# A change to a kernel

A Trainium2 kernel in Tile for eight cores. Each change is traced through the code before it is run; then its result is given, and at the end why.

## The inputs

From the reference program:

~~~python
kernel_name = 'mk_xattn_ffn_d1_seqx_r8_4cc2b4'
~~~

The reference program's inputs, by name, type and shape, before any split over the cores:

~~~text
x: bfloat16 [64, 128, 128]
ctx_1024: bfloat16 [64, 77, 128]
L0_xattn_W_ih: bfloat16 [512, 256]
L0_xattn_W_hh: bfloat16 [512, 128]
L0_xattn_b_ih: bfloat16 [512]
L0_xattn_b_hh: bfloat16 [512]
L0_xattn_Wq: bfloat16 [128, 128]
L0_xattn_Wout: bfloat16 [128, 256]
L0_xattn_b_out: bfloat16 [128]
L0_ffn_gate_w: bfloat16 [8, 128]
L0_ffn_gate_b: bfloat16 [8]
L0_ffn_expert_w: bfloat16 [8, 128, 128]
L0_ffn_expert_b: bfloat16 [8, 128]
~~~

## The kernel

This version passes the check below. Parts that the changes do not touch are left out, as marked.

~~~python
from concourse import bass, mybir
from concourse.masks import make_identity
BF = mybir.dt.bfloat16
F32 = mybir.dt.float32
I32 = mybir.dt.int32
U32 = mybir.dt.uint32
AF = mybir.ActivationFunctionType
OP = mybir.AluOpType
AX = mybir.AxisListType
ET = mybir.EngineType
NCORE = 8
B = 8
T = 128
D = 128
S = 77
NE = 8
NS = 2
NB = B // NS
NK = 4
HT = T // 2
IBLK = 42
RB = 7
GIDX = (1, 0, 2, 3)
SCORE_LIMIT = 64.0
PERIOD = 2574
LAG = 1470
# ... lines 27 to 31 left out
def kernel(tc, ins, outs):
    nc = tc.nc
    x, ctx = ins["x"], ins["ctx_1024"]
    wih, whh = ins["L0_xattn_W_ih"], ins["L0_xattn_W_hh"]
    bih, bhh = ins["L0_xattn_b_ih"], ins["L0_xattn_b_hh"]
    wq, wout, bout = ins["L0_xattn_Wq"], ins["L0_xattn_Wout"], ins["L0_xattn_b_out"]
    gw, gb = ins["L0_ffn_gate_w"], ins["L0_ffn_gate_b"]
    ew, eb = ins["L0_ffn_expert_w"], ins["L0_ffn_expert_b"]
    out = outs[0]
    with tc.sbuf_pool(name="const", bufs=1) as cp:
        x_tok = cp.tile([128, NK, 2, D], BF, name="x_tok")
        ctx_tok = cp.tile([S, B, D], BF, name="ctx_tok")
        wih_n = cp.tile([128, 4, 256], BF, name="wih_n")
        whh_n = cp.tile([128, 4, 128], BF, name="whh_n")
        wq_n = cp.tile([128, 128], BF, name="wq_n")
        wout_n = cp.tile([128, 256], BF, name="wout_n")
# ... lines 48 to 54 stand in the diff
        xr = x.rearrange("(k h) (t w) d -> h t k (w d)", h=2, w=2)
        xv = x_tok[:].rearrange("p k w d -> p k (w d)")
        nc.sync.dma_start(out=xv[0:64], in_=xr[0])
        nc.scalar.dma_start(out=xv[64:128], in_=xr[1])
        nc.sync.dma_start(out=wih_n[:], in_=wih.rearrange("(g p) k -> p g k", p=128))
        nc.scalar.dma_start(out=ctx_tok[:], in_=ctx.rearrange("b s c -> s b c"))
# ... lines 61 to 71 stand in the diff
        nc.vector.memset(ones_rows[:], 0.0)
        nc.vector.memset(ones_rows[0:2, :], 1.0)
        ones_w = cp.tile([128, IBLK * NB], BF, name="ones_w")
        nc.vector.memset(ones_w[:], 0.0)
        nc.vector.memset(ones_w[0:2, :], 1.0)
        ones = cp.tile([128, 128], BF, name="ones")
        nc.vector.memset(ones[:], 1.0)
        KT = cp.tile([128, B, 128], BF, name="KT")
        nc.gpsimd.memset(KT[:, :, S:], 0.0)
        V = cp.tile([128, B, 128], BF, name="V")
        nc.gpsimd.memset(V[64:128], 0.0)
        zones = cp.tile([128, 128], BF, name="zones")
        nc.vector.memset(zones[:], 0.0)
        nc.vector.memset(zones[:S, :], 1.0)
# ... lines 86 to 95 stand in the diff
        wx = cp.tile([128, 4, 128], BF, name="wx")
        wa = cp.tile([128, 4, 128], BF, name="wa")
        wh = cp.tile([128, 4, 128], BF, name="wh")
        woc = cp.tile([128, 128], BF, name="woc")
        woh = cp.tile([128, 128], BF, name="woh")
        ctxT = cp.tile([128, B, S], BF, name="ctxT")
        ewT = cp.tile([128, NE, 128], BF, name="ewT")
        gwT = cp.tile([128, NE], F32, name="gwT")
        attnT = cp.tile([128, NK, 2, 2, HT], BF, name="attnT")
        unsafe = cp.tile([1, 1], I32, name="unsafe")
        def ln_stats(src, tag):
            st = cp.tile([128, B, 6], F32, name="st" + tag)
            mv = cp.tile([128, B, 2], F32, name="mv" + tag)
            ve = cp.tile([128, B], F32, name="ve" + tag)
            rs = cp.tile([128, B], F32, name="rs" + tag)
            for q in range(2):
# ... lines 112 to 124 stand in the diff
            def mm(o, l, r, start=False):
# ... lines 126 to 205 stand in the diff
                TF = [cp.tile([128, NB], F32, name=f"TF{s}") for s in range(NS)]
                H = [cp.tile([128, NB], BF, name=f"H{s}") for s in range(NS)]
# ... lines 208 to 214 stand in the diff
                to = [TT[s][:, 2 * P:2 * P + 4 * NB].rearrange("p (j q) -> p j q", q=4)[:, :, 0] for s in range(NS)]
                aslot = [d1[s].rearrange("p (j q) -> p j q", q=4)[:, :, 2] for s in range(NS)]
                cflat = [SB[s][:, 4:8, :].rearrange("p a b -> p (a b)") for s in range(NS)]
                cst = [cflat[s].rearrange("p (j q) -> p j q", q=4)[:, :, 3] for s in range(NS)]
                ug = [UB[s][:, 0:2, :].rearrange("p a b -> p (a b)") for s in range(NS)]
                uv = [ug[s].rearrange("p (j q) -> p j q", q=2) for s in range(NS)]
                yf = [UB[s][:, 2:4, :].rearrange("p a b -> p (a b)") for s in range(NS)]
                yv = [yf[s].rearrange("p (k h q) -> p k h q", q=2, h=2)[:, :, :, 1] for s in range(NS)]
                for s in range(NS):
                    nc.gpsimd.memset(TT[s][:], 0.0)
                    nc.gpsimd.memset(RZ[s][:], 0.0)
                    v1 = d1[s].rearrange("p (j q) -> p j q", q=4)
                    v0 = d0[s].rearrange("p (j q) -> p j q", q=4)
                    nc.gpsimd.memset(v1[:, :, 1], 1.0)
                    nc.gpsimd.memset(v0[:, :, 1], 1.0)
                    nc.gpsimd.memset(v0[:, :, 3], 0.5)
                    nc.vector.memset(SB[s][:], 0.0)
                semA = [tc.alloc_semaphore(f"semA{s}") for s in range(NS)]
                semD = [tc.alloc_semaphore(f"semD{s}") for s in range(NS)]
                semP = [tc.alloc_semaphore(f"semP{s}") for s in range(NS)]
                semC = [tc.alloc_semaphore(f"semC{s}") for s in range(NS)]
                semY = [tc.alloc_semaphore(f"semY{s}") for s in range(NS)]
                cnt = {}
                def inc(ins, sem, key):
                    ins.then_inc(sem, 1)
                    cnt[id(sem)] = cnt.get(id(sem), 0) + 1
# ... lines 241 to 256 stand in the diff
                    return ap.rearrange("p (k h) -> p k h", h=2)
                def stage(name, s, t):
                    h = H[s]
                    A, Dv, Pe = semA[s], semD[s], semP[s]
                    key = (name, s, t)
                    if name == "PA":
                        if t:
                            i3 = gi(s, t)
                            a = attnT[:, 2 * s:2 * s + 2, (t - 1) % 2, :, (t - 1) // 2]
                            i = mm(two(GF[s][:, t, :]), wa[:, 1, :], a)
                            wt(i, A, ("A4", s, t - 1))
                            inc(i, Pe, ("PAF", s, t))
                            for k in range(3):
                                i = mm(two(i3[:, k, :]), wa[:, GIDX[1 + k], :], a)
                            inc(i, Pe, key)
                    elif name == "AF":
                        i = nc.scalar.activation(TF[s][:], GF[s][:, t, :], AF.Tanh, scale=0.5)
# ... lines 274 to 276 left out
                    elif name == "AI":
                        i = nc.scalar.activation(igo[s], gi(s, t), AF.Tanh, scale=0.5)
# ... lines 279 to 281 left out
                    elif name == "DA":
                        i = nc.vector.scalar_tensor_tensor(out=aslot[s], in0=TF[s][:], scalar=1.0, in1=cst[s], op0=OP.add, op1=OP.mult)
                        wt(i, A, ("AF", s, t))
                        inc(i, semC[s], key)
                    elif name == "DS":
                        i = nc.vector.tensor_tensor_scan(out=cflat[s], data0=d0[s], data1=d1[s], initial=0.0, op0=OP.mult, op1=OP.add)
                        i.wait_op(semC[s], 2 * (t + 1), "sem-ge")
                        inc(i, Dv, key)
                    elif name == "DM":
                        if t + IBLK < T:
                            nc.vector.memset(gi(s, t), 0.0)
                    elif name == "A2":
                        i = nc.scalar.activation(SB[s][:, 2, :], cst[s], AF.Tanh)
                        wt(i, Dv, ("DS", s, t))
                        inc(i, A, key)
                    elif name == "DH":
                        i = nc.vector.scalar_tensor_tensor(out=h[:], in0=to[s], scalar=1.0, in1=SB[s][:, 2, :], op0=OP.add, op1=OP.mult)
                        wt(i, A, ("A2", s, t))
                        inc(i, Dv, key)
                    elif name == "PK":
                        for j in range(NB):
                            i = mm(SB[s][:, 0, j:j + 1], KT[:, s * NB + j, :], h[:, j:j + 1], start=(j == 0))
                            if j == 0:
                                wt(i, Dv, ("DH", s, t))
                        inc(i, Pe, key)
                    elif name == "PW":
                        mm(uv[s][:, :, 1], woh[:], h[:], start=True)
                        if t + 1 < T:
                            i3 = gi(s, t + 1)
                            mm(GF[s][:, t + 1, :], wh[:, 1, :], h[:])
                            for k in range(3):
                                mm(i3[:, k, :], wh[:, GIDX[1 + k], :], h[:])
                    elif name == "AE":
                        i = nc.scalar.activation(EX[s][:], SB[s][:, 0, :], AF.Exp)
                        wt(i, Pe, ("PK", s, t))
                        inc(i, A, key)
                    elif name == "PZ":
                        i = mm(SB[s][:, 1, :], zones[:], EX[s][:])
                        wt(i, A, ("AE", s, t))
                        inc(i, Pe, ("PZZ", s, t))
                        for j in range(NB):
                            i = mm(uv[s][:, j, 0:1], V[:, s * NB + j, :], EX[s][:, j:j + 1])
                        inc(i, semY[s], key)
                    elif name == "DR":
                        i = nc.vector.reciprocal(out=RZ[s][:, :, 1], in_=SB[s][:, 1, :])
                        wt(i, Pe, ("PZZ", s, t))
                        inc(i, semY[s], key)
                    elif name == "DSC":
                        i = nc.vector.tensor_tensor_scan(out=yf[s], data0=RZ[s][:].rearrange("p a b -> p (a b)"), data1=ug[s],
                                                         initial=0.0, op0=OP.mult, op1=OP.add)
                        i.wait_op(semY[s], 2 * (t + 1), "sem-ge")
                        inc(i, Dv, key)
                    elif name == "A4":
# ... lines 335 to 363 stand in the diff
                hs = cp.tile([128, B], BF, name="hs")
                ats = cp.tile([128, B], BF, name="ats")
                cs = cp.tile([128, B], F32, name="cs")
                identf = cp.tile([128, 128], F32, name="identf")
                nc.vector.tensor_copy(identf[:], ident[:])
                nc.vector.memset(hs[:], 0.0)
                nc.vector.memset(ats[:], 0.0)
                nc.vector.memset(cs[:], 0.0)
                tg = cp.tile([128, 4, B], F32, name="tg")
                p1 = cp.tile([128, B], F32, name="p1")
                p2 = cp.tile([128, B], F32, name="p2")
                tcs = cp.tile([128, B], F32, name="tcs")
                scs = cp.tile([128, B], F32, name="scs")
                nm = cp.tile([B, 1], F32, name="nm")
                exs = cp.tile([B, S], F32, name="exs")
# ... lines 379 to 383 left out
                with tc.For_i(0, HT) as t2:
                    for w in range(2):
                        xt = cp.tile([128, B, 1], BF, name="xts")
                        nc.vector.tensor_copy(xt[:], xT[:].rearrange("p b (t w) -> p b t w", w=2)[:, :, bass.ds(t2, 1), w])
                        gp = rp.tile([128, 4, B], F32, name="rgp")
                        for k in range(4):
                            o = gp[:, k, :]
                            nc.tensor.matmul(o, wx[:, k, :], xt[:, :, 0], start=(k == 0), stop=False, skip_group_check=True)
                            nc.tensor.matmul(o, brow[:, k, :], ones_w[:, 0:B], start=False, stop=False, skip_group_check=True)
                            nc.tensor.matmul(o, wh[:, k, :], hs[:], start=False, stop=False, skip_group_check=True)
                            nc.tensor.matmul(o, wa[:, k, :], ats[:], start=False, stop=True, skip_group_check=True)
                        nc.scalar.activation(tg[:], gp[:], AF.Tanh, scale=0.5)
                        nc.vector.scalar_tensor_tensor(out=p1[:], in0=tg[:, 1, :], scalar=1.0, in1=cs[:], op0=OP.add, op1=OP.mult)
                        nc.vector.scalar_tensor_tensor(out=p2[:], in0=tg[:, 0, :], scalar=1.0, in1=tg[:, 2, :], op0=OP.add, op1=OP.mult)
                        nc.vector.tensor_add(p1[:], p1[:], p2[:])
                        nc.vector.tensor_scalar_mul(cs[:], p1[:], 0.5)
                        nc.scalar.activation(tcs[:], cs[:], AF.Tanh)
                        nc.vector.scalar_tensor_tensor(out=hs[:], in0=tg[:, 3, :], scalar=1.0, in1=tcs[:], op0=OP.add, op1=OP.mult)
                        scp = rp.tile([128, B], F32, name="scp")
                        for b in range(B):
                            nc.tensor.matmul(scp[:, b:b + 1], KT[:, b, :], hs[:, b:b + 1], start=(b == 0), stop=True, skip_group_check=True)
                        nc.vector.tensor_copy(scs[:], scp[:])
                        sct = rp.tile([B, 128], F32, name="sct")
                        nc.tensor.transpose(sct[:], scs[:], identf[:])
                        nc.vector.reduce_max(out=nm[:], in_=sct[:, 0:S], axis=AX.X)
                        nc.vector.tensor_scalar_mul(nm[:], nm[:], -1.0)
                        nc.scalar.activation(exs[:], sct[:, 0:S], AF.Exp, bias=nm[:, 0:1])
                        nc.vector.reduce_sum(out=zs[:], in_=exs[:], axis=AX.X)
                        nc.vector.reciprocal(out=rzs[:], in_=zs[:])
                        nc.vector.tensor_scalar_mul(als[:, 0:S], exs[:], rzs[:, 0:1])
                        alp = rp.tile([128, B], BF, name="alp")
                        nc.tensor.transpose(alp[:], als[:], ident[:B, :B])
                        nc.vector.tensor_copy(alT[:], alp[:])
                        yps = rp.tile([128, B], F32, name="yps")
                        nc.tensor.matmul(yps[:], woh[:], hs[:], start=True, stop=False, skip_group_check=True)
                        for b in range(B):
                            nc.tensor.matmul(yps[:, b:b + 1], V[:, b, :], alT[:, b:b + 1], start=False, stop=True, skip_group_check=True)
# ... lines 421 to 553 stand in the diff
                    cc.wait_inc(cc.sems[k], got[k], acquire=[every[k][:]])
# ... lines 555 to 557 stand in the diff
~~~

## The check

Each version is built for the chip and then run in the instruction-level simulator with its race detector on. The run must end, and the outputs must be finite and agree with the reference within bounds. A version can fail by a data race, a semaphore race, a deadlock, NaN or inf, wrong values, a read of memory that it has not written, or a refusal by the build. The simulator fills memory that was never written with NaN and refuses most reads of bytes that still belong to an earlier tile. Tile gives a tile its slot at its first write; tiles of one tag take their slots in the order in which the code first writes them, while other ready work may be reordered; a deadlock over slots is found when the kernel is built.

## Change 1, to the kernel above

~~~diff
--- before.py
+++ after.py
@@ -48,7 +48,8 @@
         brow = cp.tile([128, 4, 128], BF, name="brow")
         bo_row = cp.tile([128, 128], BF, name="bo_row")
         ew_n = cp.tile([128, NE, 128], BF, name="ew_n")
-        eb_row = cp.tile([128, NE * 128], BF, name="eb_row")
+        ebT = cp.tile([128, NE], BF, name="ebT")
+        ew_z = cp.tile([128, NE, 128], BF, name="ew_z")
         gw_n = cp.tile([NE, 128], BF, name="gw_n")
         gb_bc = cp.tile([128, NE], BF, name="gb_bc")
         warm = cp.tile([128, 1], F32, name="warm")
@@ -61,11 +62,11 @@
         nc.gpsimd.memset(brow[:], 0.0)
         nc.sync.dma_start(out=brow[0:1, :, :], in_=bih.rearrange("(o g n) -> o g n", o=1, g=4))
         nc.sync.dma_start(out=brow[1:2, :, :], in_=bhh.rearrange("(o g n) -> o g n", o=1, g=4))
-        nc.scalar.dma_start(out=wq_n[:], in_=wq[:, :])
+        nc.sync.dma_start(out=wq_n[:], in_=wq[:, :])
+        nc.sync.dma_start(out=wout_n[:], in_=wout[:, :])
         nc.sync.dma_start(out=whh_n[:], in_=whh.rearrange("(g p) k -> p g k", p=128))
-        nc.scalar.dma_start(out=wout_n[:], in_=wout[:, :])
         nc.vector.memset(warm[:], 0.0)
-        nc.scalar.activation(warm[:], warm[:], AF.Tanh)
+        nc.scalar.activation(warm[:], warm[:], AF.Exp)
         ident = cp.tile([128, 128], BF, name="ident")
         make_identity(nc, ident[:])
         ones_rows = cp.tile([128, 128], BF, name="ones_rows")
@@ -86,10 +87,8 @@
         half = cp.tile([128, B], F32, name="half")
         nc.vector.memset(half[:], -0.5)
         nc.gpsimd.memset(bo_row[:], 0.0)
-        nc.scalar.dma_start(out=bo_row[0:1, :], in_=bout.rearrange("(o n) -> o n", o=1))
-        nc.gpsimd.memset(eb_row[:], 0.0)
-        nc.scalar.dma_start(out=ew_n[:], in_=ew.rearrange("e o d -> o e d"))
-        nc.sync.dma_start(out=eb_row[0:1, :], in_=eb.rearrange("e o -> (e o)").rearrange("(o n) -> o n", o=1))
+        nc.sync.dma_start(out=bo_row[0:1, :], in_=bout.rearrange("(o n) -> o n", o=1))
+        nc.sync.dma_start(out=ew_n[:], in_=ew.rearrange("e o d -> o e d"))
         nc.sync.dma_start(out=gw_n[:], in_=gw[:, :])
         nc.sync.dma_start(out=gb_bc[:], in_=gb.rearrange("(o n) -> o n", o=1).to_broadcast((128, NE)))
         xT = cp.tile([128, B, T], BF, name="xT")
@@ -112,13 +111,16 @@
                 js = range(4 * q, 4 * q + 4)
                 cs = slice(4 * q, 4 * q + 4)
                 for j in js:
-                    nc.vector.bn_stats(out=st[:, j, :], in_=src[:, j, :])
+                    nc.vector.bn_stats(out=st[:, j, :], in_=src(j))
                 for j in js:
                     nc.vector.bn_aggr(out=mv[:, j, :], in_=st[:, j, :])
                 nc.vector.tensor_scalar_add(ve[:, cs], mv[:, cs, 1], 1e-5)
                 nc.gpsimd.tensor_tensor(out=rs[:, cs], in0=ve[:, cs], in1=half[:, cs], op=OP.pow)
             return mv, rs
         x3 = x_tok[:].rearrange("p k w d -> p (k w) d")
+        nc.gpsimd.dma_start(out=ebT[:], in_=eb.rearrange("e o -> o e"))
+        nc.gpsimd.tensor_tensor(out=ew_z[:], in0=ew_n[:], in1=ew_n[:, :, 0:1].to_broadcast((128, NE, 128)), op=OP.subtract)
+        nc.gpsimd.tensor_copy(ew_z[:, :, 0:1], ebT[:].unsqueeze(2))
         with tc.psum_pool(name="gp", bufs=1) as gpool:
             GF = [gpool.tile([128, T, NB], F32, name=f"GF{s}") for s in range(NS)]
             GI = [gpool.tile([128, IBLK, 3, NB], F32, name=f"GI{s}") for s in range(NS)]
@@ -126,80 +128,82 @@
                 return nc.tensor.matmul(o, l, r, start=start, stop=True, skip_group_check=True)
             def xs(s, t0, n):
                 return xT[:, s * NB:(s + 1) * NB, t0:t0 + n].rearrange("p b t -> p t b")
+            def refill(s, g, q):
+                k = q % 3
+                t0 = g * RB
+                c0 = t0 % IBLK
+                n = min(RB, T - t0)
+                dst = GI[s][:, c0:c0 + n, k, :]
+                if q < 3:
+                    mm(dst, wx[:, GIDX[1 + k], :], xs(s, t0, n), start=(g + q == 0))
+                else:
+                    mm(dst, brow[:, GIDX[1 + k], :], ones_w[:, 0:n * NB])
+            def fill_f(s, q, part):
+                dst = GF[s][:, 32 * q:32 * q + 32, :]
+                if part == 0:
+                    mm(dst, wx[:, 1, :], xs(s, 32 * q, 32), start=(q == 0))
+                else:
+                    mm(dst, brow[:, 1, :], ones_w[:, 0:128])
             with tc.psum_pool(name="pp", bufs=1) as pp:
-                mv1, rs1 = ln_stats(x3, "a")
+                mv1, rs1 = ln_stats(lambda j: x3[:, j, :], "a")
                 xh = cp.tile([128, B, D], BF, name="xh")
                 nc.vector.tensor_scalar_mul(wih_n[:, 2, :], wih_n[:, 2, :], 2.0)
                 nc.vector.tensor_scalar_mul(brow[0:2, 2, :], brow[0:2, 2, :], 2.0)
                 pw_ = pp.tile([128, 8, 128], BF, name="tw")
                 for g in range(4):
                     nc.tensor.transpose(pw_[:, g, :], wih_n[:, g, 0:128], ident[:])
-                for g in range(4):
-                    nc.tensor.transpose(pw_[:, 4 + g, :], wih_n[:, g, 128:256], ident[:])
                 nc.scalar.copy(wx[:], pw_[:, 0:4, :])
-                nc.scalar.copy(wa[:], pw_[:, 4:8, :])
+                for h in range(2):
+                    p = pp.tile([128, 4, 128], BF, name=f"tc{h}")
+                    for i in range(4):
+                        nc.tensor.transpose(p[:, i, :S], ctx_tok[:, 4 * h + i, :], ident[:S, :S])
+                    nc.scalar.copy(ctxT[:, 4 * h:4 * h + 4, :], p[:, :, :S])
                 for s in range(NS):
                     for j in range(4 * s, 4 * s + 4):
                         nc.vector.tensor_scalar(out=xh[:, j, :], in0=x3[:, j, :], scalar1=mv1[:, j, 0:1],
                                                 scalar2=rs1[:, j:j + 1], op0=OP.subtract, op1=OP.mult)
-                    p = pp.tile([128, 4, 128], BF, name=f"tx{s}")
+                    p = pp.tile([128, 4, 128], BF, name="tx")
                     for i in range(4):
                         nc.tensor.transpose(p[:, i, :], xh[:, 4 * s + i, :], ident[:])
                     for k in range(2):
                         b0 = 4 * s + 2 * k
                         nc.vector.tensor_copy(xT[:, b0:b0 + 2, :].rearrange("p h (t w) -> p w h t", w=2),
                                               p[:, 2 * k:2 * k + 2, :].rearrange("p w (h t) -> p w h t", h=2))
-                    for q in range(4):
-                        dst = GF[s][:, 32 * q:32 * q + 32, :]
-                        mm(dst, wx[:, 1, :], xs(s, 32 * q, 32), start=(q == 0))
-                        mm(dst, brow[:, 1, :], ones_w[:, 0:128])
-                    for k in range(3):
-                        mm(GI[s][:, :, k, :], wx[:, GIDX[1 + k], :], xs(s, 0, IBLK), start=(k == 0))
-                        mm(GI[s][:, :, k, :], brow[:, GIDX[1 + k], :], ones_w[:])
+                    fill_f(s, 0, 0)
+                    fill_f(s, 0, 1)
+                    for g in range(2):
+                        for q in range(6):
+                            refill(s, g, q)
+                    if s == 0:
+                        for h in range(2):
+                            pk = pp.tile([128, 4, S], F32, name=f"tc{h}")
+                            nc.tensor.matmul(pk[:], wq_n[:], ctxT[:, 4 * h:4 * h + 4, :])
+                            nc.scalar.mul(KT[:, 4 * h:4 * h + 4, :S], pk[:], 0.5)
                 nc.vector.tensor_scalar_mul(whh_n[:, 0:2, :], whh_n[:, 0:2, :], 0.5)
                 nc.vector.tensor_scalar_mul(whh_n[:, 3, :], whh_n[:, 3, :], 0.5)
+                p = pp.tile([128, 8, 128], BF, name="tw")
+                for g in range(2):
+                    nc.tensor.transpose(p[:, 4 + g, :], wout_n[:, 128 * g:128 * g + 128], ident[:])
+                for g in range(4):
+                    nc.tensor.transpose(p[:, g, :], whh_n[:, g, :], ident[:])
+                nc.vector.tensor_copy(woc[:], p[:, 4, :])
+                nc.vector.tensor_scalar_mul(woh[:], p[:, 5, :], 0.5)
+                nc.vector.tensor_copy(wh[:], p[:, 0:4, :])
                 for h in range(2):
-                    p = pp.tile([128, 8, 128], BF, name="tw")
-                    for i in range(4):
-                        nc.tensor.transpose(p[:, i, :S], ctx_tok[:, 4 * h + i, :], ident[:S, :S])
-                    nc.vector.tensor_copy(ctxT[:, 4 * h:4 * h + 4, :], p[:, 0:4, :S])
-                    pk = pp.tile([128, 4, S], F32, name="pk")
-                    nc.tensor.matmul(pk[:], wq_n[:], ctxT[:, 4 * h:4 * h + 4, :])
-                    nc.scalar.mul(KT[:, 4 * h:4 * h + 4, :S], pk[:], 0.5)
-                    if h == 0:
-                        p = pp.tile([128, 8, 128], BF, name="tw")
-                        for g in range(4):
-                            nc.tensor.transpose(p[:, g, :], whh_n[:, g, :], ident[:])
-                        for g in range(2):
-                            nc.tensor.transpose(p[:, 4 + g, :], wout_n[:, 128 * g:128 * g + 128], ident[:])
-                        nc.scalar.copy(wh[:], p[:, 0:4, :])
-                        nc.vector.tensor_copy(woc[:], p[:, 4, :])
-                        nc.vector.tensor_scalar_mul(woh[:], p[:, 5, :], 0.5)
-                    pv = pp.tile([S, 4, 128], F32, name="pk")
+                    pv = pp.tile([S, 4, 128], F32, name=f"tc{h}")
                     for i in range(4):
                         nc.tensor.matmul(pv[:, i, :], ctxT[:, 4 * h + i, :], woc[:], start=(i == 0), stop=False, skip_group_check=True)
                     for i in range(4):
                         nc.tensor.matmul(pv[:, i, :], ones_rows[:, :S], bo_row[:], start=False, stop=True, skip_group_check=True)
                     nc.scalar.copy(V[:S, 4 * h:4 * h + 4, :], pv[:])
+                p = pp.tile([128, 4, 128], BF, name="tx")
+                for g in range(4):
+                    nc.tensor.transpose(p[:, g, :], wih_n[:, g, 128:256], ident[:])
+                nc.vector.tensor_copy(wa[:], p[:])
+                kneg = cp.tile([128, B, S], BF, name="kneg")
                 kabs = cp.tile([128, B, S], BF, name="kabs")
-                nc.scalar.activation(kabs[:], KT[:, :, :S], AF.Abs)
-                ps = pp.tile([S, B], F32, name="pk")
-                for b in range(B):
-                    nc.tensor.matmul(ps[:, b:b + 1], kabs[:, b, :], ones[:, 0:1], start=(b == 0), stop=True, skip_group_check=True)
-                kmx = cp.tile([S, 1], F32, name="kmx")
-                nc.vector.reduce_max(out=kmx[:], in_=ps[:], axis=AX.X)
-                kfl = cp.tile([S, 1], BF, name="kfl")
-                nc.vector.tensor_scalar(out=kfl[:], in0=kmx[:], scalar1=SCORE_LIMIT / 2, scalar2=None, op0=OP.is_gt)
-                pf = pp.tile([1, 1], F32, name="pk")
-                nc.tensor.matmul(pf[:], kfl[:], ones[:S, 0:1], start=True, stop=True)
-                nc.vector.tensor_scalar(out=unsafe[:], in0=pf[:], scalar1=0.5, scalar2=None, op0=OP.is_gt)
-                p = pp.tile([128, 8, 128], BF, name="tw")
-                for e in range(NE):
-                    nc.tensor.transpose(p[:, e, :], ew_n[:, e, :], ident[:])
-                nc.vector.tensor_copy(ewT[:], p[:])
-                p = pp.tile([128, 8, 128], BF, name="tw")
-                nc.tensor.transpose(p[:, 0, :NE], gw_n[:, :], ident[:NE, :NE])
-                nc.vector.tensor_scalar_mul(gwT[:], p[:, 0, :NE], 1.0 / T)
+                nc.gpsimd.tensor_scalar_mul(kneg[:], KT[:, :, :S], -1.0)
+                nc.gpsimd.tensor_tensor(out=kabs[:], in0=KT[:, :, :S], in1=kneg[:], op=OP.max)
             with tc.psum_pool(name="sp", bufs=1) as sp:
                 P = 4 * NB + 2
                 TT = [cp.tile([128, 12 * NB + 8], F32, name=f"TT{s}") for s in range(NS)]
@@ -208,7 +212,8 @@
                 EX = [cp.tile([128, NB], BF, name=f"E{s}") for s in range(NS)]
                 RZ = [cp.tile([128, NB, 2], F32, name=f"RZ{s}") for s in range(NS)]
                 SB = [sp.tile([128, 8, NB], F32, name=f"SB{s}") for s in range(NS)]
-                UB = [sp.tile([128, 4, NB], F32, name=f"UB{s}") for s in range(NS)]
+                UX = [sp.tile([128, 64], F32, name=f"UB{s}") for s in range(NS)]
+                UB = [UX[s][:, 0:4 * NB].rearrange("p (a b) -> p a b", a=4) for s in range(NS)]
                 d1 = [TT[s][:, 0:4 * NB] for s in range(NS)]
                 d0 = [TT[s][:, 4 * NB:8 * NB] for s in range(NS)]
                 igo = [TT[s][:, 0:3 * P].rearrange("p (g w) -> p g w", g=3)[:, :, 0:4 * NB].rearrange("p g (j q) -> p g j q", q=4)[:, :, :, 0] for s in range(NS)]
@@ -241,16 +246,6 @@
                     cnt[key] = cnt[id(sem)]
                 def wt(ins, sem, key):
                     return ins.wait_op(sem, cnt[key], "sem-ge")
-                def refill(s, g, q):
-                    k = q % 3
-                    t0 = g * RB
-                    c0 = t0 % IBLK
-                    n = min(RB, T - t0)
-                    dst = GI[s][:, c0:c0 + n, k, :]
-                    if q < 3:
-                        mm(dst, wx[:, GIDX[1 + k], :], xs(s, t0, n))
-                    else:
-                        mm(dst, brow[:, GIDX[1 + k], :], ones_w[:, 0:n * NB])
                 def gi(s, t):
                     return GI[s][:, t % IBLK, :, :]
                 def two(ap):
@@ -335,29 +330,65 @@
                         i = nc.scalar.activation(attnT[:, 2 * s:2 * s + 2, t % 2, :, t // 2], yv[s], AF.Tanh)
                         wt(i, Dv, ("DSC", s, t))
                         inc(i, A, key)
+                kmx = cp.tile([S, 1], F32, name="kmx")
+                kfl = cp.tile([S, 1], BF, name="kfl")
+                semG = tc.alloc_semaphore("semG")
+                ks = UX[1][:S, 32:32 + B]
+                kc = UX[1][0:1, 48:49]
+                def guard(n):
+                    if n == 0:
+                        for b in range(B):
+                            i = mm(ks[:, b:b + 1], kabs[:, b, :], ones[:, 0:1])
+                    elif n == 1:
+                        i = nc.vector.reduce_max(out=kmx[:], in_=ks, axis=AX.X)
+                    elif n == 2:
+                        i = nc.vector.tensor_scalar(out=kfl[:], in0=kmx[:], scalar1=SCORE_LIMIT / 2, scalar2=None, op0=OP.is_gt)
+                    elif n == 3:
+                        i = mm(kc, kfl[:], ones[:S, 0:1])
+                    else:
+                        i = nc.vector.tensor_scalar(out=unsafe[:], in0=kc, scalar1=0.5, scalar2=None, op0=OP.is_gt)
+                    if n:
+                        i.wait_op(semG, n, "sem-ge")
+                    i.then_inc(semG, 1)
                 ev = []
                 for t in range(T):
                     for s in range(NS):
                         for k, o in OFF.items():
                             ev.append((t * PERIOD + s * LAG + o, k, s, t))
-                for g in range(IBLK // RB, (T + RB - 1) // RB):
-                    for s in range(NS):
+                for s in range(NS):
+                    early = [("FI", (s, g), q) for g in range(2, IBLK // RB) for q in range(6)]
+                    early += [("FF", (s, q), part) for q in range(1, 4) for part in range(2)]
+                    for n, e in enumerate(early):
+                        ev.append(((1 + n) * PERIOD + s * LAG + 1600,) + e)
+                    for g in range(IBLK // RB, (T + RB - 1) // RB):
                         for q in range(6):
                             ev.append(((g * RB - IBLK + RB + 2 + q) * PERIOD + s * LAG + 1600, "FI", (s, g), q))
+                for n in range(5):
+                    ev.append(((36 + n) * PERIOD + LAG + 2200, "GD", n, 0))
                 ev.sort(key=lambda e: e[0])
                 done = {}
                 with tc.tile_critical(name="recurrence", done=done):
                     for _, k, a_, b_ in ev:
                         if k == "FI":
                             refill(a_[0], a_[1], b_)
+                        elif k == "FF":
+                            fill_f(a_[0], a_[1], b_)
+                        elif k == "GD":
+                            guard(a_)
                         else:
                             stage(k, a_, b_)
                     for s in range(NS):
-                        done[(semA[s], cnt[id(semA[s])])] = [attnT, TT[s], TF[s], EX[s], SB[s], UB[s], GF[s]]
-                        done[(semD[s], cnt[id(semD[s])])] = [H[s], RZ[s], UB[s], TT[s], TF[s], GI[s], SB[s]]
+                        done[(semA[s], cnt[id(semA[s])])] = [attnT, TT[s], TF[s], EX[s], SB[s], UX[s], GF[s]]
+                        done[(semD[s], cnt[id(semD[s])])] = [H[s], RZ[s], UX[s], TT[s], TF[s], GI[s], SB[s]]
                         done[(semP[s], cnt[id(semP[s])])] = [GF[s], GI[s], SB[s], KT, zones, H[s], EX[s], attnT, wa, xT, wx, brow, ones_w, wh, woh]
                         done[(semC[s], 2 * T)] = [TT[s], TF[s], SB[s], GI[s]]
-                        done[(semY[s], 2 * T)] = [RZ[s], SB[s], UB[s], V, EX[s]]
+                        done[(semY[s], 2 * T)] = [RZ[s], SB[s], UX[s], V, EX[s]]
+                    done[(semG, 5)] = [kmx, kfl, unsafe, kabs, ones, UX[1]]
+        xpool = tc.psum_pool(name="xp", bufs=1)
+        xpp = xpool.__enter__()
+        xp = [xpp.tile([128, 4, 128], F32, name=f"xp{q}") for q in range(2)]
+        for q in range(2):
+            nc.tensor.matmul(xp[q][:], ident[:], x3[:, 4 * q:4 * q + 4, :], start=True, stop=False, skip_group_check=True)
         redo = nc.values_load(unsafe[0:1, 0:1], min_val=0, max_val=1)
         with tc.If(redo > 0):
             with tc.psum_pool(name="rp", bufs=1) as rp:
@@ -421,133 +452,149 @@
                         nc.scalar.activation(ats[:], yps[:], AF.Tanh)
                         nc.vector.tensor_copy(attnT[:, :, w, :, bass.ds(t2, 1)], ats[:].rearrange("p (k h o) -> p k h o", h=2, o=1))
         with tc.psum_pool(name="fp", bufs=1) as fp:
-            x1 = cp.tile([128, B, D], F32, name="x1")
             atok = cp.tile([128, B, D], BF, name="atok")
-            nc.scalar.activation(warm[:], warm[:], AF.Gelu)
+            nc.scalar.activation(warm[:], attnT[:, 3, 1, 1, HT - 1:HT], AF.Gelu)
+            def at(j):
+                return attnT[:, j // 2, j % 2, :, :].rearrange("p h t -> p (h t)")
+            def xj(j):
+                return xp[j // 4][:, j % 4, :]
+            for j in range(B):
+                nc.tensor.matmul(xj(j), at(j), ident[:], start=False, stop=True, skip_group_check=True)
             for q in range(2):
                 p = fp.tile([128, 4, 128], BF, name=f"ft{q}")
                 for i in range(4):
-                    j = 4 * q + i
-                    nc.tensor.transpose(p[:, i, :], attnT[:, j // 2, j % 2, :, :].rearrange("p h t -> p (h t)"), ident[:])
-                nc.vector.tensor_add(x1[:, 4 * q:4 * q + 4, :], x3[:, 4 * q:4 * q + 4, :], p[:])
+                    nc.tensor.transpose(p[:, i, :], at(4 * q + i), ident[:])
                 nc.scalar.copy(atok[:, 4 * q:4 * q + 4, :], p[:])
-            mv2, rs2 = ln_stats(x1, "b")
+            mv2, rs2 = ln_stats(xj, "b")
             nmr = cp.tile([128, B], F32, name="nmr")
             rh = cp.tile([128, B], BF, name="rh")
+            nh = cp.tile([128, B], BF, name="nh")
             rr = cp.tile([128, B, 2, 2], BF, name="rr")
-            sm = cp.tile([128, B, 2], F32, name="sm")
-            ones32 = cp.tile([128, 128], F32, name="ones32")
+            rm = cp.tile([128, B, 2, 2], BF, name="rm")
+            oneh = cp.tile([128, 2, 128], F32, name="oneh")
             nc.gpsimd.memset(rr[:], 0.0)
-            nc.gpsimd.memset(sm[:], 0.0)
-            nc.gpsimd.memset(ones32[:], 1.0)
+            nc.gpsimd.memset(rm[:], 0.0)
+            nc.gpsimd.memset(oneh[:], 0.0)
+            for h in range(2):
+                nc.gpsimd.memset(oneh[:, h, 64 * h:64 * h + 64], 1.0)
             nc.vector.scalar_tensor_tensor(out=nmr[:], in0=mv2[:, :, 0], scalar=-1.0, in1=rs2[:], op0=OP.mult, op1=OP.mult)
             nc.vector.tensor_copy(rh[:], rs2[:])
+            nc.gpsimd.tensor_copy(nh[:], nmr[:])
             for h in range(2):
                 pr = slice(64 * h, 64 * h + 64)
                 nc.vector.tensor_copy(rr[pr, :, h, 0], rh[pr, :])
                 nc.vector.tensor_sub(rr[pr, :, h, 1], rs2[pr, :], rh[pr, :])
-                nc.vector.tensor_copy(sm[pr, :, h], nmr[pr, :])
-            pl = fp.tile([128, NK, 2, 2], F32, name="pl")
-            nc.tensor.matmul(pl[:, :, :, 0], ones32[:], sm[:].rearrange("p (k w) h -> p w k h", w=2)[:, 0], start=True, stop=False, skip_group_check=True)
-            nc.tensor.matmul(pl[:, :, :, 0], ones32[:], sm[:].rearrange("p (k w) h -> p w k h", w=2)[:, 1], start=False, stop=False, skip_group_check=True)
+                nc.gpsimd.tensor_copy(rm[pr, :, h, 0], nh[pr, :])
+                nc.gpsimd.tensor_sub(rm[pr, :, h, 1], nmr[pr, :], nh[pr, :])
+            gl = fp.tile([128, 128], F32, name="gl")
+            pl = gl[:, 0:16].rearrange("p (k h q) -> p k h q", k=NK, h=2)
             for j in range(B):
-                nc.tensor.matmul(pl[:, j // 2, :, :], x3[:, j, :], rr[:, j, :, :], start=False, stop=False, skip_group_check=True)
-                nc.tensor.matmul(pl[:, j // 2, :, :], atok[:, j, :], rr[:, j, :, :], start=False, stop=True, skip_group_check=True)
+                nc.tensor.matmul(pl[:, j // 2, :, :], x3[:, j, :], rr[:, j, :, :], start=(j == 0), stop=False, skip_group_check=True)
+                nc.tensor.matmul(pl[:, j // 2, :, :], atok[:, j, :], rr[:, j, :, :], start=False, stop=False, skip_group_check=True)
+            for j in range(B):
+                nc.tensor.matmul(pl[:, j // 2, :, :], ones[:], rm[:, j, :, :], start=False, stop=True, skip_group_check=True)
             pooled = cp.tile([128, B], F32, name="pooled")
-            nc.vector.reduce_sum(out=pooled[:], in_=pl[:].rearrange("p k h q -> p (k h) q"), axis=AX.X)
+            nc.vector.reduce_sum(out=pooled[:], in_=gl[:, 0:16].rearrange("p (b q) -> p b q", q=2), axis=AX.X)
+            tw = fp.tile([128, 8, 128], BF, name="twe")
+            nc.tensor.transpose(tw[:, 0, :NE], gw_n[:, :], ident[:NE, :NE])
+            nc.scalar.mul(gwT[:], tw[:, 0, :NE], 1.0 / T)
+            te = fp.tile([128, 8, 128], BF, name="ft0")
+            for e in range(NE):
+                nc.tensor.transpose(te[:, e, :], ew_z[:, e, :], ident[:])
+            nc.scalar.copy(ewT[:], te[:])
             pg = cp.tile([128, B, NE], F32, name="pg")
             nc.vector.tensor_tensor(out=pg[:], in0=gwT[:].unsqueeze(1).to_broadcast((128, B, NE)),
                                     in1=pooled[:].unsqueeze(2).to_broadcast((128, B, NE)), op=OP.mult)
-            lp = fp.tile([128, B, NE], F32, name="lp")
-            nc.tensor.matmul(lp[:], ones32[:], pg[:], start=True, stop=True)
-            lg = cp.tile([128, B, NE], F32, name="lg")
-            nc.vector.tensor_tensor(out=lg[:], in0=lp[:], in1=gb_bc[:].unsqueeze(1).to_broadcast((128, B, NE)), op=OP.add)
-            top = cp.tile([128, B, 8], F32, name="top")
-            idx = cp.tile([128, B, 8], U32, name="idx")
-            sel = cp.tile([1, B * 2 + 1], I32, name="sel")
-            for b in range(B):
-                nc.vector.max(out=top[:, b, :], in_=lg[:, b, :])
-            for b in range(B):
-                nc.vector.max_index(out=idx[:, b, :], in_max=top[:, b, :], in_values=lg[:, b, :])
-            nc.vector.tensor_copy(sel[0:1, 0:16].rearrange("p (b i) -> p b i", i=2), idx[0:1, :, 0:2])
-            tie = cp.tile([1, B], F32, name="tie")
-            nc.vector.tensor_tensor(out=tie[:], in0=top[0:1, :, 2], in1=top[0:1, :, 1], op=OP.is_ge)
-            nc.vector.reduce_max(out=sel[0:1, 16:17], in_=tie[:], axis=AX.X)
+            pgv = pg[:].rearrange("p (k h) e -> p h k e", h=2)
+            lp = gl[:, 64:64 + NK * NE].rearrange("p (k e) -> p k e", k=NK)
+            for h in range(2):
+                nc.tensor.matmul(lp, oneh[:, h, :], pgv[:, h], start=(h == 0), stop=(h == 1), skip_group_check=True)
+            lg = cp.tile([128, NK, NE], F32, name="lg")
+            nc.vector.tensor_tensor(out=lg[:], in0=lp, in1=gb_bc[:].unsqueeze(1).to_broadcast((128, NK, NE)), op=OP.add)
+            top = cp.tile([128, NK, 8], F32, name="top")
+            idx = cp.tile([128, NK, 8], U32, name="idx")
+            sel = cp.tile([128, NK * 2], I32, name="sel")
+            tie = cp.tile([128, NK], F32, name="tie")
+            tied = cp.tile([128, 1], I32, name="tied")
             dd = cp.tile([128, NK], F32, name="dd")
             thd = cp.tile([128, NK], F32, name="thd")
             gt = cp.tile([128, NK, 2], F32, name="gt")
-            tv = top[:].rearrange("p (k h) e -> p k h e", h=2)
-            for h in range(2):
-                pr = slice(64 * h, 64 * h + 64)
-                nc.vector.tensor_sub(dd[pr, :], tv[pr, :, h, 0], tv[pr, :, h, 1])
+            for k in range(NK):
+                nc.vector.max(out=top[:, k, :], in_=lg[:, k, :])
+            for k in range(NK):
+                nc.vector.max_index(out=idx[:, k, :], in_max=top[:, k, :], in_values=lg[:, k, :])
+            nc.vector.tensor_tensor(out=tie[:], in0=top[:, :, 2], in1=top[:, :, 1], op=OP.is_ge)
+            nc.vector.tensor_copy(sel[:].rearrange("p (k i) -> p k i", i=2), idx[:, :, 0:2])
+            nc.vector.reduce_max(out=tied[:], in_=tie[:], axis=AX.X)
+            nc.vector.tensor_sub(dd[:], top[:, :, 0], top[:, :, 1])
             nc.scalar.activation(thd[:], dd[:], AF.Tanh, scale=0.5)
             for i in range(2):
                 nc.vector.tensor_scalar(out=gt[:, :, i], in0=thd[:], scalar1=0.5 - i, scalar2=0.5, op0=OP.mult, op1=OP.add)
             xb = cp.tile([128, B, D], BF, name="xb")
             x2T = cp.tile([128, B, 2, 128], BF, name="x2T")
             nc.gpsimd.memset(x2T[:], 0.0)
-            onesh = cp.tile([128, 2, 128], BF, name="onesh")
-            nc.gpsimd.memset(onesh[:], 0.0)
-            for h in range(2):
-                nc.gpsimd.memset(onesh[0:1, h, 64 * h:64 * h + 64], 1.0)
+            nc.gpsimd.memset(xb[:], 1.0)
             for q in range(2):
-                p = fp.tile([128, 4, 128], BF, name=f"ft{q}")
+                p = fp.tile([128, 4, 128], BF, name="ft1")
                 for i in range(4):
                     j = 4 * q + i
-                    nc.scalar.activation(xb[:, j, :], x1[:, j, :], AF.Identity, bias=nmr[:, j:j + 1], scale=rs2[:, j:j + 1])
+                    if i < 3:
+                        nc.scalar.activation(xb[:, j, 1:], xj(j)[:, 1:], AF.Identity, bias=nmr[:, j:j + 1], scale=rs2[:, j:j + 1])
+                    else:
+                        nc.vector.tensor_scalar(out=xb[:, j, 1:], in0=xj(j)[:, 1:], scalar1=rs2[:, j:j + 1], scalar2=nmr[:, j:j + 1],
+                                                op0=OP.mult, op1=OP.add)
                     nc.tensor.transpose(p[:, i, :], xb[:, j, :], ident[:])
                 for h in range(2):
                     nc.scalar.copy(x2T[:, 4 * q:4 * q + 4, h, 64 * h:64 * h + 64], p[:, :, 64 * h:64 * h + 64])
-            tied = nc.values_load(sel[0:1, 16:17], min_val=0, max_val=1)
-            with tc.If(tied > 0):
-                gex = cp.tile([128, B, NE], F32, name="gex")
-                gat = cp.tile([128, B, NE], F32, name="gat")
-                gsum = cp.tile([128, B], F32, name="gsum")
-                gall = cp.tile([128, NK, NE], F32, name="gall")
-                nc.vector.tensor_tensor(out=gex[:], in0=lg[:], in1=top[:, :, 0:1].to_broadcast((128, B, NE)), op=OP.subtract)
-                nc.scalar.activation(gex[:], gex[:], AF.Exp)
-                nc.vector.tensor_tensor(out=gat[:], in0=lg[:], in1=top[:, :, 1:2].to_broadcast((128, B, NE)), op=OP.is_ge)
+            t0 = nc.values_load(tied[0:1, 0:1], min_val=0, max_val=1)
+            t1 = nc.values_load(tied[64:65, 0:1], min_val=0, max_val=1)
+            with tc.If(t0 + t1 > 0):
+                gex = cp.tile([128, NK, NE], F32, name="gex")
+                gat = cp.tile([128, NK, NE], F32, name="gat")
+                gsum = cp.tile([128, NK], F32, name="gsum")
+                nc.vector.tensor_tensor(out=gex[:], in0=lg[:], in1=top[:, :, 0:1].to_broadcast((128, NK, NE)), op=OP.subtract)
+                nc.scalar.activation(gex[:], gex[:], AF.Tanh, scale=0.5)
+                nc.vector.tensor_scalar(out=gat[:], in0=gex[:], scalar1=-1.0, scalar2=1.0, op0=OP.mult, op1=OP.add)
+                nc.vector.reciprocal(out=gat[:], in_=gat[:])
+                nc.vector.scalar_tensor_tensor(out=gex[:], in0=gex[:], scalar=1.0, in1=gat[:], op0=OP.add, op1=OP.mult)
+                nc.vector.tensor_tensor(out=gat[:], in0=lg[:], in1=top[:, :, 1:2].to_broadcast((128, NK, NE)), op=OP.is_ge)
                 nc.vector.tensor_mul(gat[:], gat[:], gex[:])
                 nc.vector.reduce_sum(out=gsum[:], in_=gat[:], axis=AX.X)
                 nc.vector.reciprocal(out=gsum[:], in_=gsum[:])
-                nc.vector.tensor_tensor(out=gat[:], in0=gat[:], in1=gsum[:].unsqueeze(2).to_broadcast((128, B, NE)), op=OP.mult)
-                gv = gat[:].rearrange("p (k h) e -> p k h e", h=2)
-                for h in range(2):
-                    pr = slice(64 * h, 64 * h + 64)
-                    nc.vector.tensor_copy(gall[pr, :, :], gv[pr, :, h, :])
+                nc.vector.tensor_tensor(out=gat[:], in0=gat[:], in1=gsum[:].unsqueeze(2).to_broadcast((128, NK, NE)), op=OP.mult)
                 nc.vector.memset(gt[:], 0.0)
                 for j in range(B):
                     for e0 in (0, 4):
-                        yd = fp.tile([128, 4, 128], F32, name="yd")
+                        yd = fp.tile([128, 4, 128], F32, name="yp0")
                         nc.tensor.matmul(yd[:], x2T[:, j, 0, :], ewT[:, e0:e0 + 4, :], start=True, stop=False)
-                        nc.tensor.matmul(yd[:], x2T[:, j, 1, :], ewT[:, e0:e0 + 4, :], start=False, stop=False)
-                        nc.tensor.matmul(yd[:], ones_rows[:], eb_row[:, e0 * 128:(e0 + 4) * 128], start=False, stop=True)
+                        nc.tensor.matmul(yd[:], x2T[:, j, 1, :], ewT[:, e0:e0 + 4, :], start=False, stop=True)
                         yg = cp.tile([128, 4, 128], F32, name="ygd")
                         nc.scalar.activation(yg[:], yd[:], AF.Gelu)
                         for e in range(4):
-                            nc.vector.scalar_tensor_tensor(out=x1[:, j, :], in0=yg[:, e, :], scalar=gall[:, j // 2, e0 + e:e0 + e + 1],
-                                                           in1=x1[:, j, :], op0=OP.mult, op1=OP.add)
+                            nc.vector.scalar_tensor_tensor(out=xj(j), in0=yg[:, e, :], scalar=gat[:, j // 2, e0 + e:e0 + e + 1],
+                                                           in1=xj(j), op0=OP.mult, op1=OP.add)
             fin = cp.tile([128, NK, 2, D], BF, name="fin")
             every = [cp.tile([128, NCORE, 2 * D], BF, name=f"every{k}") for k in range(NK)]
-            _, picks = nc.values_load_multi_w_load_instructions(sel[0:1, 0:16], engines=[ET.PE], min_val=0, max_val=NE - 1,
+            picks = []
+            for h in range(2):
+                _, v = nc.values_load_multi_w_load_instructions(sel[64 * h:64 * h + 1, :], engines=[ET.PE], min_val=0, max_val=NE - 1,
                                                                 skip_runtime_bounds_check_because="max_index gives a position below NE")
+                picks.append(v)
             with tc.collective(replica_groups=[list(range(8))], shared_outs=[e[:] for e in every], sems=NK) as cc:
                 got = []
                 for k in range(NK):
                     yp = fp.tile([128, 2, 2, 128], F32, name=f"yp{k % 2}")
-                    for w in range(2):
-                        j = 2 * k + w
-                        for h in range(2):
-                            for i in range(2):
-                                e = picks[(2 * k + h) * 2 + i]
-                                o = yp[:, w, i, :]
-                                nc.tensor.matmul(o, x2T[:, j, h, :], ewT[:, bass.ds(e, 1), :], start=(w + h + i == 0), stop=False, skip_group_check=True)
-                                nc.tensor.matmul(o, onesh[:, h, :], eb_row[:].rearrange("p (e o) -> p e o", e=NE)[:, bass.ds(e, 1), :],
-                                                 start=False, stop=True, skip_group_check=True)
-                        yg = cp.tile([128, 2, 128], F32, name=f"yg{j % 4}")
-                        nc.scalar.activation(yg[:], yp[:, w, :, :], AF.Gelu)
-                        nc.vector.scalar_tensor_tensor(out=x1[:, j, :], in0=yg[:, 0, :], scalar=gt[:, k, 0:1], in1=x1[:, j, :], op0=OP.mult, op1=OP.add)
-                        nc.vector.scalar_tensor_tensor(out=fin[:, k, w, :], in0=yg[:, 1, :], scalar=gt[:, k, 1:2], in1=x1[:, j, :], op0=OP.mult, op1=OP.add)
+                    for h in range(2):
+                        for i in range(2):
+                            w_ = ewT[:, bass.ds(picks[h][2 * k + i], 1), :]
+                            for w in range(2):
+                                nc.tensor.matmul(yp[:, w, i, :], x2T[:, 2 * k + w, h, :], w_, start=(w + h + i == 0), stop=(h == 1), skip_group_check=True)
+                    yg = cp.tile([128, 2, 2, 128], F32, name=f"yg{k}")
+                    yu = cp.tile([128, 2, 128], F32, name=f"yu{k}")
+                    xk = xp[k // 2][:, 2 * (k % 2):2 * (k % 2) + 2, :]
+                    nc.scalar.activation(yg[:], yp[:], AF.Gelu)
+                    nc.vector.scalar_tensor_tensor(out=yu[:], in0=yg[:, :, 0, :], scalar=gt[:, k, 0:1], in1=xk, op0=OP.mult, op1=OP.add)
+                    nc.vector.scalar_tensor_tensor(out=fin[:, k, :, :], in0=yg[:, :, 1, :], scalar=gt[:, k, 1:2], in1=yu[:], op0=OP.mult, op1=OP.add)
                     got.append(cc.remote_dma_broadcast_einops(every[k][:], fin[:, k, :, :].rearrange("p w d -> p (w d)"),
                                                               remote_sem=cc.sems[k], repeat="R p f -> S p R f"))
                 for k in range(NK):
@@ -555,3 +602,4 @@
                     ov = out.rearrange("(r k h) (t w) d -> k h t r (w d)", k=NK, h=2, w=2)
                     nc.sync.dma_start(out=ov[k, 0], in_=every[k][0:64])
                     nc.scalar.dma_start(out=ov[k, 1], in_=every[k][64:128])
+        xpool.__exit__(None, None, None)
~~~

### Trace

1. The diff in order.
- `eb_row` goes; `ebT` [128,8] and `ew_z` [128,8,128] arrive.
- Weight DMAs move to the sync queue; `warm` uses Exp.
- `ln_stats` takes a function. A gpsimd DMA fills `ebT`; gpsimd builds `ew_z`.
- `refill` moves up and gains `start`; `fill_f` is new. Prep fills only groups 0 and 1 of `GI` and quarter 0 of `GF`. Pool `pp` has tags `tw`, `tc0`, `tc1`, `tx`.
- `kneg` and `kabs` come from gpsimd. `UB` becomes a view of `UX` [128,64].
- `guard(0..4)` with `semG`, events `FF` and `GD`, and more `FI` events enter the critical section; `done` is extended.
- `xp0`, `xp1` hold the residual in PSUM across the redo block.
- The tail is rewritten: `rm`, `oneh`, `gl`, half-wise gates, `tied`, `picks`, expert loop.

2. PSUM banks. `GF` is 128·4·4 = 2048 B and `GI` is 42·3·4·4 = 2016 B, so `gp` holds 4 banks. `pp` has four tags of at most 2048 B: 8. `sp` has `SB0`, `SB1`, `UB0`, `UB1`: 8. After `gp` closes, `xp` takes 2, and `rp` adds `rgp`, `scp`, `sct`, `alp`, `yps`: 7. `fp` has `ft0`, `ft1`, `gl`, `twe`, `yp0`, `yp1`: 6, and 8 with `xp`. `yd` uses tag `yp0`. It fits.

3. Do the `pp` tags cycle? `tx` serves s=0, s=1, then the `wa` transposes; each is read by vector copies before the next first write. `tc0` serves the context transpose, `pk`, `pv`, where `pk` needs `ctxT`, copied out of the prior tile. `tw` serves `pw_` and then `whh_n` and `wout_n`. No later tile feeds an earlier one, so no slot cycle.

4. Partial fills and written-bits. `start=(g + q == 0)` clears the `GI[s]` bank once; q=1 and q=2 land on clear bits and overwrite, q=3..5 add the bias. Group 2 columns 14..20 are untouched, so their bits are still clear when `FI` arrives and the first write overwrites. The Trainium skill's PSUM page states that overwrite rule. `fill_f` with q=1..3 behaves likewise in `GF`.

5. Are the fills in time? `early` has 4·6 = 24 `FI` and 6 `FF`. Group 2 is at periods 1..6; its first user is `PW` at t=13. Group 5 is at periods 19..24, used by `PW` at t=34. `FF` q=1 is at periods 25 and 26, used at t=31 (slot 32); q=3 at 29 and 30, used at t=95. All share the PE queue, whose matmuls complete in order, so each fill precedes its users.

6. Can a fill collide with reads of its bank? `FF` writes `GF[s]`, read by `AF`. `AF(t)` leads through `DA`, `DS`, `A2`, `DH` to `PK(t)`'s wait, and `AF(t+1)` waits for `PAF(t+1)`, later on PE. The offset 1600 is that of the earlier refills into `GI[s]`; `OFF` itself is left out, so the exact neighbours cannot be read. If 1600 falls after `PK`, `FF` is ordered by the same chain as `PW`'s write of `GF`.

7. Guard values. `mm(ks[:, b:b + 1], ...)` has no start. `PW` opens with `start=True` on `uv[s]` in the same bank at every t, clearing bits in all four quadrants; columns 32..39 are otherwise unwritten, so each is overwritten. Column 48 for `kc` likewise. `PW` never names those columns, and clearing bits leaves the data, so `reduce_max` a period later sees the sums.

8. Guard order. `semG` goes 1, 2, 3, 4, 5; guard n waits for n, and only one increment can reach each value. DVE n=1, n=2 and n=4 and PE n=3 are each a period apart in event order, so no queue blocks behind its own successor. `kmx` to `kfl` is ordered by semaphore. `done[(semG, 5)]` covers `unsafe`, which `values_load` reads.

9. Bank sharing of the guard. `ks` and `kc` lie in the bank of `UB1`. Guard 0 on PE at `36*PERIOD + LAG + 2200` has no wait. `DSC(1,36)` on DVE and `A4(1,36)` on ACT touch columns 0..15 of that bank. Does anything on PE wait for `A4(1,36)` first? Only `PA(1,37)` does, through `("A4", s, t - 1)`, and it follows unless its offset is below -374. Bytes are disjoint, so there is no byte race. On the chip this could be a collision: the PSUM page asks for semaphores by bank and quadrant. Guard 1's read on DVE may likewise meet `A4`'s read on ACT. Whether accesses overlap depends on `OFF`, which is left out. The suspicion stays open and is the main risk.

10. `ew_z` algebra. Normalised rows sum to zero over d, so W·xh = Σ over d>0 of (W[d] − W[0])·xh[d]. Column 0 of `ew_z` then takes `ebT`, and `xb` keeps 1.0 in column 0 from the memset, because the activations write `1:`. Transposed, row 0 of `x2T` is 1 for the tokens of its half and 0 elsewhere, so the bias enters once. `ebT` is loaded before the copy that reads it; gpsimd operands are SBUF.

11. Residual. `xp[q]` opens with `ident` × `x3` over 512 columns and `start=True`, then `at(j)` × `ident` adds, giving x plus attention by token. The redo rewrites `attnT` before those matmuls, and its own pool has other banks. Vector reads `xk` as the only PSUM tensor input; in the tie path `xj(j)` is PSUM input and fp32 output while `yg` is SBUF.

12. Router. `pl` starts at j=0 only; k=1 columns find clear bits. `rm` high and low parts through `ones` add the token sum of `nmr` to each d. `lp`'s start clears bits of `gl`, but `pl` was already reduced into `pooled`, on which `pg` depends. `oneh` for h=0 and h=1 gives partitions 0..63 and 64..127 their own batch's logits. `sel` rows 0 and 64 thus give `picks[h][2k+i]`, matching `gt[:, k, i]` per half.

13. Tie path: (1+tanh(x/2))·1/(1−tanh(x/2)) equals exp(x), with x ≤ 0, so the denominator is at least 1. Fine.

14. Expert loop: start only at w=h=i=0; the other three h=0 blocks overwrite on clear bits, and h=1 adds with zero rows for the other half. `yg[:, :, 0, :]`, `xk` and `yu` are all [128,2,128]. `xpool.__exit__` follows `fp`'s close.

15. Weighing. Values, slots, written-bits and semaphores close. The riskiest new access is the guard's matmul into `UX[1]`: by bytes it is closed by `ks = UX[1][:S, 32:32 + B]`, and `i.wait_op(semG, n, "sem-ge")` orders the chain; by bank it is not closed by any printed wait. No certain fault is found, so a pass is forecast, with a bank conflict as the leading alternative.

Verdict before the run: it passes the check (chance of passing: 64 in 100).

### Result

The version was refused by the build.

~~~text
AssertionError: tensor_tensor on nc.gpsimd: max with in0 dt.bfloat16, in1 dt.bfloat16 and out dt.bfloat16 has no Pool-engine datapath: with a floating-point out the Pool engine runs only pow, or add, subtract and mult on floating-point inputs (neuron-cc: NCC_IBIR766 "the Pool engine only supports pow/add/subtract/mult for float TensorTensor", or NCC_IXCG966 / NCC_IXCG083 when in0 is a 32- or 64-bit integer); use nc.vector.tensor_tensor
~~~

## Trying a fix

The build stops at a GpSimd `tensor_tensor` whose operation is `max` and whose two inputs and output are bfloat16. The message allows that form only `pow`, or `add`, `subtract` and `mult` on floating-point inputs. The change set this off with `nc.gpsimd.tensor_tensor(out=kabs[:], in0=KT[:, :, :S], in1=kneg[:], op=OP.max)`, which replaced the `AF.Abs` activation; `KT`, `kneg` and `kabs` are all `BF` tiles. The other printed GpSimd two-tensor lines use `pow`, `subtract` or `tensor_sub`, which the rule allows. A repair can form the same maximum of K and its negative on an engine that has the operation. `nc.vector.tensor_tensor` does so and still keeps the absolute value off the scalar engine, so only this line's engine changes; `kneg` can stay on GpSimd.

~~~diff
--- before.py
+++ after.py
@@ -204,5 +204,5 @@
                 kabs = cp.tile([128, B, S], BF, name="kabs")
                 nc.gpsimd.tensor_scalar_mul(kneg[:], KT[:, :, :S], -1.0)
-                nc.gpsimd.tensor_tensor(out=kabs[:], in0=KT[:, :, :S], in1=kneg[:], op=OP.max)
+                nc.vector.tensor_tensor(out=kabs[:], in0=KT[:, :, :S], in1=kneg[:], op=OP.max)
             with tc.psum_pool(name="sp", bufs=1) as sp:
                 P = 4 * NB + 2
~~~

VectorE has the maximum, both SBUF inputs start at partition 0, and Tile orders `kneg` before it and `kabs` before the critical section. No tile or bank is added. The build stopped before the recurrence, so the rest of the change is still untested: the guard in the bank of `UB1`, the new fills, the residual held in PSUM and the selection loads from partition 64. Those outweigh the risk of the patched line itself. Chance of passing: 77 in 100.

The patched version failed with a data race.

~~~text
concourse.bass_interp.WorkerRaceCondition: Worker process crashed during simulation: 1 (exit code 1), 2 (exit code 1), 3 (exit code 1), 4 (exit code 1), 5 (exit code 1), 6 (exit code 1), 7 (exit code 1), 8 (exit code 1)
Worker 1 raised bass_rust.PsumBankConflict: PSUM bank conflict (core 0): DVE READ(UB1_334) and the earlier PE WRITE(UB1_334) both use PSUM bank 7, partitions 0-31, and nothing orders them: the earlier instruction is PE instruction #1596 and engine DVE is only synchronized with PE instructions through #1588. Two engines may not access one 2048-byte PSUM bank within the same 32-partition quadrant at the same time, reads included and whether or not their bytes overlap (here partitions 0-76 on PE and 0-127 on DVE): the bank is one single-ported RAM per partition and the hardware does not arbitrate [cut]
[cut]
~~~

### A second try, on top of the first

The first fault is gone: the build passed, and a second fault that it hid now shows. DVE reads `UB1`, bank 7, over partitions 0-127, which fits `DSC`; PE writes it over 0-76, the `S` rows of guard 0. DVE is synchronized through #1588 and the write is #1596, eight later: guard 0's eight matmuls, likely issued just after the `V` matmuls that `DSC` waits for. The `GD` events set this off, since guard 0 has no wait. With the existing waits, guards 0 and 3 have to follow `A4(1,t-1)` and precede the `V` matmuls of `PZ(1,t)`; guards 1 and 4, which wait only on `semG`, must also precede `DH(1,t)`, which releases `PW`. Placing PE guards after `PA(1,t)` and DVE guards after `DA(1,t)` gives both through existing waits. The same slip threatened guards 1, 3 and 4, so all move.

~~~diff
--- before.py
+++ after.py
@@ -364,6 +364,5 @@
                         for q in range(6):
                             ev.append(((g * RB - IBLK + RB + 2 + q) * PERIOD + s * LAG + 1600, "FI", (s, g), q))
-                for n in range(5):
-                    ev.append(((36 + n) * PERIOD + LAG + 2200, "GD", n, 0))
+                gplan = {("PA", 37): 0, ("DA", 37): 1, ("DA", 38): 2, ("PA", 39): 3, ("DA", 39): 4}
                 ev.sort(key=lambda e: e[0])
                 done = {}
@@ -374,8 +373,8 @@
                         elif k == "FF":
                             fill_f(a_[0], a_[1], b_)
-                        elif k == "GD":
-                            guard(a_)
                         else:
                             stage(k, a_, b_)
+                            if a_ == 1 and (k, b_) in gplan:
+                                guard(gplan[(k, b_)])
                     for s in range(NS):
                         done[(semA[s], cnt[id(semA[s])])] = [attnT, TT[s], TF[s], EX[s], SB[s], UX[s], GF[s]]
~~~

`PA` waits for `A4` of the step before, so the guard matmuls meet no reader, and `DSC` waits for the later `PZ`. `semG` puts each guard read after its matmul; `DH` behind it on DVE holds back `PK` and `PW`. No wait points backwards, and `semG` still ends at 5. `PW` of the step before has cleared the written-bits. What remains is the untested tail: the residual in PSUM, the shared `gl` bank and the expert loop. Chance of passing: 80 in 100.

The patched version passed the check.

The run confirms both mends: the Pool `max` is gone and the guard no longer meets `DSC` in its bank (not run on a chip). The patch cures both faults and adds no wait. It gives up `kabs` on Pool and the guard's own event times: five periods become steps 37 to 39. That guard 0 stood just behind the `V` matmuls, and that `PW` follows `PK`, rests on the left-out `OFF`. No run tested the moves of guards 1, 3 and 4 alone.

## Why change 1 failed

The rule that decides the refusal stands in the build's message. Before the change, `nc.scalar.activation(kabs[:], KT[:, :, :S], AF.Abs)` formed the absolute value on ScalarE, outside that rule.

The second fault falls under the rule of the Trainium skill's PSUM page: accesses by two engines to one bank and quadrant need an order, even over disjoint bytes. Before the change, the sums stood in `ps` and `pf`, tiles of `pp` used outside the recurrence, where Tile set the order. Inside `tile_critical` Tile adds no waits between the body's own instructions; here only the waits written by hand order one engine's instructions of the body against another's.

On a chip. The build refuses this version, so no program exists and nothing reaches a chip.

The trace in hindsight. No step tested the `kabs` line. Step 1 only recorded "`kneg` and `kabs` come from gpsimd", and step 10's "gpsimd operands are SBUF" checked memory for `ew_z`, not which operation the engine has. The printed code showed `op=OP.max` with three `BF` tiles; the list of permitted operations came with the message. Step 15 therefore forecast a pass from a list that holds no check of the operations that an engine accepts.

Step 9 was right to leave the guard's sharing of the `UB1` bank open. Once the refusal was mended, the simulator reported that guard's write against a DVE read. The step saw that guard 0 has no wait and that `DSC(1,36)` touches the bank, and then asked only what on PE waits for `A4(1,36)`. No printed wait puts guard 0 after `DSC(1,36)`, which was enough to call the order missing unless `OFF` supplied it. Step 15 named this as the leading alternative but still weighed it below a pass.

Steps 7 and 8 hold: the written-bits and the order among the guards needed no mending, and the patched version keeps both.

To carry over. When an elementwise step moves to Pool, check the operation together with its instruction form and dtypes: a floating-point tensor-tensor there takes pow, add, subtract or mult, and max is refused by the build. When work moves into a hand-synchronised section, order each PSUM access against the other engines' accesses to its bank and quadrant, even where the columns are disjoint.
